# A change to a kernel

A Trainium2 kernel in Tile for eight cores. Each change is traced through the code before it is run; then its result is given, and at the end why.

## The inputs

From the reference program:

~~~python
kernel_name = 'mk_perceiver_d1_seqx_r2_2c8477'
~~~

The reference program's inputs, by name, type and shape, before any split over the cores:

~~~text
x: bfloat16 [1, 512, 512]
ctx_1024: bfloat16 [1, 8192, 512]
L0_xattn_w_sim: bfloat16 [1536]
L0_xattn_b_sim: bfloat16 [1]
L0_xattn_W_qv: bfloat16 [2048, 512]
L0_xattn_b_qv: bfloat16 [512]
L0_attn_Wq: bfloat16 [512, 1024]
L0_attn_bq: bfloat16 [1024]
L0_attn_Wk: bfloat16 [512, 256]
L0_attn_bk: bfloat16 [256]
L0_attn_Wv: bfloat16 [512, 256]
L0_attn_bv: bfloat16 [256]
L0_attn_Wo: bfloat16 [1024, 512]
L0_attn_bo: bfloat16 [512]
L0_ffn_gate_w: bfloat16 [512, 8]
L0_ffn_sh_gate: bfloat16 [512, 1024]
L0_ffn_sh_up: bfloat16 [512, 1024]
L0_ffn_sh_down: bfloat16 [1024, 512]
L0_ffn_rt_gate: bfloat16 [8, 512, 1024]
L0_ffn_rt_up: bfloat16 [8, 512, 1024]
L0_ffn_rt_down: bfloat16 [8, 1024, 512]
~~~

## The kernel

This version passes the check below. Parts that the changes do not touch are left out, as marked.

~~~python
import numpy as np
import concourse.bass as bass
from concourse import mybir
from contextlib import ExitStack
AX = ("core_a", "core_b", "hbm")
GROUPS = [list(range(8))]
BF = mybir.dt.bfloat16
F32 = mybir.dt.float32
I32 = mybir.dt.int32
ACTF = mybir.ActivationFunctionType
ALU = mybir.AluOpType
AXX = mybir.AxisListType.X
CAP = 128
WARM0 = 8
def input_shard_spec():
    return {
        "ctx_1024": (None, AX, None),
        "L0_ffn_rt_gate": (AX, None, None),
        "L0_ffn_rt_up": (AX, None, None),
        "L0_ffn_rt_down": (AX, None, None),
    }
def _consts():
    p = np.arange(128)
    ident = np.eye(128, dtype=np.float32)
# ... lines 25 to 52 left out
def kernel(tc, ins, outs):
# ... lines 54 to 67 left out
    mm = nc.tensor.matmul
    V, A, G = nc.vector, nc.scalar, nc.gpsimd
    st = ExitStack()
    ET = mybir.EngineType
    with st, tc.manual_schedule(engines={ET.PE, ET.Activation, ET.DVE, ET.SP}):
        sb = st.enter_context(tc.sbuf_pool(name="sb", bufs=1))
# ... lines 74 to 79 left out
        def S(name):
            return ps_s.tile([128, 512], F32, name=name, tag="s")
        def T(name, dt=BF):
            return ps_t.tile([128, 1024 if dt == BF else 512], dt, name=name, tag="t")
        def O(name):
            return ps_o.tile([128, 512], F32, name=name, tag="o")
        dma = nc.sync.dma_start
        xt = [p1.tile([128, 512], BF, name=f"xt{c}") for c in range(4)]
        ct = [p1.tile([128, 2, 512], BF, name=f"ct{j}") for j in range(4)]
        cv = ctx.rearrange("(p j) d -> p j d", j=8)
        identt = sb.tile([128, 128], BF, name="identt")
        w12 = sb.tile([12, 128], BF, name="w12")
# ... lines 92 to 100 left out
        wqv = p1.tile([128, 17, 512], BF, name="wqv")
        wv_v = ins["L0_xattn_W_qv"][:, :].rearrange("(c p) n -> p c n", p=128)
        G.memset(wqv[:, 16, :], 0.0)
        xo = sb.tile([64, 512], BF, name="xo")
        w1b = p1.tile([128, 512], BF, name="w1b")
        cf = sb.tile([128, 144], F32, name="cf")
        cbf = sb.tile([128, 528], BF, name="cbf")
# ... lines 108 to 117 left out
        wkk = sb.tile([128, 5, 256], BF, name="wkk")
        wvv = sb.tile([128, 5, 256], BF, name="wvv")
        wq = sb.tile([128, 5, 1024], BF, name="wq")
        wkr = sb.tile([128, 5, 256], BF, name="wkr")
        wqp = sb.tile([128, 5, 1024], BF, name="wqp")
# ... lines 123 to 126 left out
        rope = sb.tile([128, 257], F32, name="rope")
        dma(out=rope[:], in_=c_rope[bass.ds(pid, 1), :, :].rearrange("a p f -> (a p) f"))
        ropv = rope[:, 0:256].rearrange("p (k s t) -> p k s t", k=2, s=2)
        eid = rope[:, 256:257]
        mrow = sb.tile([128, 128], BF, name="mrow")
        dma(out=mrow[:], in_=c_mask[bass.ds(pid, 1), :, :].rearrange("a p f -> (a p) f"))
        gwb = sb.tile([128, 4, 8], BF, name="gwb")
# ... lines 134 to 137 left out
        wo = sb.tile([128, 9, 512], BF, name="wo")
        G.memset(wo[:, 8, :], 0.0)
        shg = sb.tile([128, 4, 1024], BF, name="shg")
        shu = sb.tile([128, 4, 1024], BF, name="shu")
        shd = sb.tile([128, 8, 512], BF, name="shd")
        rtg = sb.tile([128, 4, 1024], BF, name="rtg")
        rtu = sb.tile([128, 4, 1024], BF, name="rtu")
        rtd = sb.tile([128, 8, 512], BF, name="rtd")
        def load_o():
            wo_v = ins["L0_attn_Wo"][:, :].rearrange("(b h g d) n -> h d b g n", b=2, h=2, g=4)
            for hh in range(2):
                for b in range(2):
                    dma(out=wo[64 * hh : 64 * hh + 64, 4 * b : 4 * b + 4, :], in_=wo_v[hh, :, b])
            dma(out=wo[0:1, 8, :], in_=ins["L0_attn_bo"][None, :])
        def load_m(t_, src):
            dma(out=t_[:], in_=src.rearrange("(c p) n -> p c n", p=128))
        ident = identt[:]
# ... lines 155 to 162 left out
        ones = sb.tile([128, 128], BF, name="ones")
        V.memset(ones[:], 1.0)
        wrm = sb.tile([128, 512], BF, name="wrm")
        V.memset(wrm[:], 0.0)
        def warm(n):
            w_ = S("warm")
            for _ in range(n):
                mm(w_[:, 0:512], lhsT=wrm[:, 0:128], rhs=wrm[:], start=True, stop=True)
        warm(WARM0)
        onesd = sb.tile([128, 128], BF, name="onesd")
        V.memset(onesd[:], 1.0 / 512.0)
        onesf = sb.tile([128, 128], F32, name="onesf")
        V.memset(onesf[:], 1.0)
        epst = sb.tile([128, 1], F32, name="epst")
        V.memset(epst[:], 1e-5)
        wf = sb.tile([128, 3, 4], F32, name="wf")
        w2f, w3f = wf[:, 1, :], wf[:, 2, :]
        gwf = sb.tile([128, 4, 8], F32, name="gwf")
        G.tensor_copy(gwf[:], gwb[:])
        e64 = sb.tile([128, 4, 64], BF, name="e64")
        G.memset(e64[:], 0.0)
        for c in range(4):
            G.tensor_copy(e64[:, c, 16 * c : 16 * c + 16], e16)
        def rstd(out, var, P):
            A.activation(out, var, ACTF.Ln, bias=epst[0:P, :])
            A.activation(out, out, ACTF.Exp, scale=-0.5)
        def ln_stat(src, P, name):
            b6 = wk.tile([P, 6], F32, name=name + "_b6", tag="b6")
            mv = sb.tile([P, 2], F32, name=name + "_mv")
            rs = sb.tile([P, 1], F32, name=name + "_rs")
            V.bn_stats(b6[:], src)
            V.bn_aggr(mv[:], b6[:])
            return mv, rs
        def ln_rs(st_, P=128):
            rstd(st_[1][:], st_[0][:, 1:2], P)
        def ln_norm(dst, src, st_):
            V.tensor_scalar(dst, src, st_[0][:, 0:1], st_[1][:, 0:1], op0=ALU.subtract, op1=ALU.mult)
        hc = [p1.tile([128, 512], BF, name=f"hc{c}") for c in range(4)]
        gT = [p1.tile([128, 4, 256], BF, name=f"gT{h}") for h in range(2)]
        cT = [p1.tile([128, 4, 512], BF, name=f"cT{h}") for h in range(2)]
        def ctx_transpose(j2, pool, engs):
            dst = cT[j2 // 2][:, :, (j2 % 2) * 256 : (j2 % 2) * 256 + 256]
            for q_ in range(2):
                t = pool[0].tile([128, 1024], BF, name="ctp", tag=pool[1])
                for d_ in range(2):
                    for jj in range(2):
                        nc.tensor.transpose(t[:, (d_ * 2 + jj) * 128 : (d_ * 2 + jj + 1) * 128], ct[j2][:, jj, (2 * q_ + d_) * 128 : (2 * q_ + d_) * 128 + 128], ident)
                engs[q_](dst[:, 2 * q_ : 2 * q_ + 2], t[:, 0:512].rearrange("p (d k) -> p d k", d=2))
        def hc_transpose(h):
            for q_ in range(2):
                t = (ps_o if h else ps_s).tile([128, 1024], BF, name="htp", tag="o" if h else "s")
# ... lines 214 to 223 left out
        nmh = sb.tile([128, 4, 2], F32, name="nmh")
        negm = sb.tile([128, 4], F32, name="negm")
        lsum = sb.tile([128, 4], F32, name="lsum")
        lsh = sb.tile([128, 4, 2], F32, name="lsh")
        sts, pts, pTs = {}, {}, {}
        def smax(c, h):
            V.tensor_reduce(nmh[:, c, h : h + 1], sts[c, h][:], axis=AXX, op=ALU.max, negate=True)
        def smm(c, h, red=True):
            s = sts[c, h] = O("s") if c == 2 else S("s")
            for dc in range(4):
                mm(s[:], lhsT=gT[c // 2][:, dc, (c % 2) * 128 : (c % 2) * 128 + 128], rhs=cT[h][:, dc, :], start=(dc == 0), stop=(dc == 3))
            if red:
                smax(c, h)
        def sexp(c):
            V.tensor_tensor(negm[:, c : c + 1], nmh[:, c, 0:1], nmh[:, c, 1:2], op=ALU.min)
            pts[c] = [wk.tile([128, 512], BF, name=f"pt{h}", tag=f"pt{h}") for h in range(2)]
            for h in range(2):
                A.activation(pts[c][h][:], sts[c, h][:], ACTF.Exp, bias=negm[:, c : c + 1], accum_out=lsh[:, c, h : h + 1])
        def ptrans(c):
            pTs[c] = []
            for h, eng in ((0, V.tensor_copy), (1, A.copy)):
                tp = T("ptp")
                for j in range(4):
                    nc.tensor.transpose(tp[:, j * 128 : j * 128 + 128], pts[c][h][:, j * 128 : j * 128 + 128], ident)
                pT = wk.tile([128, 4, 128], BF, name=f"pT{h}", tag=f"pT{h}", bufs=3)
                eng(pT[:].rearrange("p a b -> p (a b)"), tp[:, 0:512])
                pTs[c].append(pT)
        def pv(c, sl=slice(0, 512)):
            o = O("o")
            for j in range(8):
                mm(o[:, 0 : sl.stop - sl.start], lhsT=pTs[c][j // 4][:, j % 4, :], rhs=ct[j // 2][:, j % 2, sl], start=(j == 0), stop=(j == 7))
            return o
        a1 = sb.tile([128, 4], F32, name="a1")
        def a1_dot(c):
            junk = wk.tile([128, 512], BF, name="junk", tag="junk")
            V.scalar_tensor_tensor(junk[:], hc[c][:], 1.0, w1b[:], op0=ALU.mult, op1=ALU.mult, accum_out=a1[:, c : c + 1])
        wqb = sb.tile([128, 8], BF, name="wqb")
        wob = sb.tile([128, 9], BF, name="wob")
        wqs = sb.tile([128, 8], F32, name="wqs")
        wos = sb.tile([128, 9], F32, name="wos")
        def fold_rows(w, n, name, after=None):
            f = p1.tile([128, n, 128], F32, name=name)
            if after is not None:
                G.tensor_copy(f[:, 0, 0:1], after)
            for j in range(0, n, 4):
                e = min(j + 4, n)
                G.tensor_tensor(f[:, j:e], w[:, j:e, 0:128], w[:, j:e, 128:256], op=ALU.add)
                for d in (256, 384):
                    G.tensor_tensor(f[:, j:e], f[:, j:e], w[:, j:e, d : d + 128], op=ALU.add)
            for d in (64, 32):
                G.tensor_tensor(f[:, :, 0:d], f[:, :, 0:d], f[:, :, d : 2 * d], op=ALU.add)
            return f
        def row_sum(k):
            junk = wk.tile([128, 512], BF, name="junka", tag="junka")
            A.activation(junk[:], wo[:, k, :], ACTF.Copy, accum_out=wos[:, k : k + 1])
        def reorder_q(b, h, eng):
            eng(
                wqp[:, :, b * 512 : b * 512 + 512].rearrange("p k (g h d) -> p k h g d", g=4, h=2)[:, :, h],
                wq[:, :, b * 512 + h * 256 : b * 512 + h * 256 + 256].rearrange("p k (g d) -> p k g d", g=4),
            )
        fq = fold_rows(wqv[:, 4:12, :], 8, "fq")
# ... lines 285 to 322 left out
        msend = sb.tile([128, 4], F32, name="msend")
        V.tensor_scalar_mul(msend[:], negm[:], -1.0)
        mall = sb.tile([128, 8, 4], F32, name="mall")
# ... lines 326 to 328 left out
        V.tensor_copy(wo[0:1, 0, 0:1], mall[0:1, 0, 0:1])
        mg = sb.tile([128, 4], F32, name="mg")
        V.tensor_reduce(mg[:], mall[:].rearrange("p r c -> p c r"), axis=AXX, op=ALU.max)
        wgt = sb.tile([128, 4], F32, name="wgt")
# ... lines 333 to 339 left out
        osA = p1.tile([128, 3, 516], BF, name="osA")
        osB = p1.tile([128, 1, 516], BF, name="osB")
        V.tensor_tensor(lsum[:], lsh[:, :, 0], lsh[:, :, 1], op=ALU.add)
        lw = sb.tile([128, 4], F32, name="lw")
        V.tensor_tensor(lw[:], lsum[:], wgt[:], op=ALU.mult)
        V.tensor_scalar_mul(osA[:, 0, 0:512], o0[:], wgt[:, 0:1])
        for os_, sl in ((osA, slice(0, 3)), (osB, slice(3, 4))):
# ... lines 347 to 350 left out
        a1_dot(0)
        o1 = pv(1)
        ptrans(3)
        a1_dot(1)
        a1_dot(2)
        a1_dot(3)
        M = sb.tile([128, 4], F32, name="M")
        V.tensor_tensor(M[:], mg[:], a1[:], op=ALU.add)
        mx1 = sb.tile([128, 1], F32, name="mx1")
        V.tensor_reduce(mx1[:], M[:], axis=AXX, op=ALU.max)
        ln_rs(so, 64)
        V.tensor_reduce(wqs[:], fq[:, :, 0:32], axis=AXX, op=ALU.add)
        V.tensor_scalar_mul(wqb[:], wqs[:], 1.0 / 512.0)
        A.activation(osA[:, 1, 0:512], o1[:], ACTF.Copy, scale=wgt[:, 1:2])
        o2 = pv(2)
        V.tensor_scalar_mul(osA[:, 2, 0:512], o2[:], wgt[:, 2:3])
        tm = T("mxT", F32)
        nc.tensor.transpose(tm[0:1, 0:128], mx1[:], identf)
        o3a = pv(3, slice(0, 256))
        o3b = pv(3, slice(256, 512))
        mxp = sb.tile([128, 1], F32, name="mxp")
        G.memset(mxp[:], 0.0)
        V.tensor_reduce(mxp[0:1, :], tm[0:1, 0:128], axis=AXX, op=ALU.max)
        hco = sb.tile([64, 512], BF, name="hco")
# ... lines 375 to 377 left out
        fT = sb.tile([128, 17, 64], BF, name="fT")
        G.memset(fT[:, 16, :], 1.0)
        tT = T("hcoT")
        for dc in range(4):
# ... lines 382 to 385 left out
        nmx = sb.tile([128, 1], F32, name="nmx")
        V.tensor_scalar_mul(nmx[:], t[:, 0:1], -1.0)
        eb = sb.tile([128, 4], BF, name="eb")
        A.activation(eb[:], M[:], ACTF.Exp, bias=nmx[:, 0:1])
        mps = O("mps")
        x1ps = O("x1ps")
        def mean1(stop):
            for k in range(4, 12):
                mm(mps[:, 0:64], lhsT=wqb[:, k - 4 : k - 3].to_broadcast([128, 128]), rhs=fT[:, k, :], start=False, stop=(stop and k == 11), skip_group_check=True)
# ... lines 395 to 398 left out
        def x1_part(ks, last=False):
            for k in ks:
                for n in range(4):
                    mm(x1ps[:, n * 64 : n * 64 + 64], lhsT=wqv[:, k, n * 128 : n * 128 + 128], rhs=fT[:, k, :], start=False, stop=(last and k == 11), skip_group_check=True)
        reorder_q(0, 0, A.copy)
        reorder_q(0, 1, A.copy)
        orA = p1.tile([128, 3, 516], BF, name="orA")
        orB = p1.tile([128, 1, 516], BF, name="orB")
        with tc.collective(replica_groups=GROUPS, shared_outs=[orA[:], orB[:]], sems=2) as cc:
            SZ = {"S": 8, "R": 8, "q": 16}
            incA = cc.remote_dma_broadcast_einops(orA[:], osA[:], remote_sem=cc.sems[0], rearrange="R (S q) c f -> S (R q) c f", sizes=SZ)
            incB = cc.remote_dma_broadcast_einops(orB[:], osB[:], remote_sem=cc.sems[1], rearrange="R (S q) c f -> S (R q) c f", sizes=SZ)
            cc.wait_inc(cc.sems[0], incA, acquire=[orA[:]])
            cc.wait_inc(cc.sems[1], incB, acquire=[orB[:]])
        x1_part([16, 0, 1])
        t = T("hb", F32)
        for dc in range(4):
            for c in range(4):
                mm(t[:, dc : dc + 1], lhsT=hc[c][:, dc * 128 : dc * 128 + 128], rhs=eb[:, c : c + 1], start=(c == 0), stop=(c == 3))
        for c in range(4):
            mm(t[:, 4:5], lhsT=ones[:], rhs=eb[:, c : c + 1], start=(c == 0), stop=(c == 3))
        re = sb.tile([128, 1], F32, name="re")
        V.reciprocal(re[:], t[:, 4:5])
        hcbar = sb.tile([128, 4], F32, name="hcbar")
        V.tensor_scalar_mul(hcbar[:], t[:, 0:4], re[:, 0:1])
        G.tensor_tensor(fT[:, 12:16, :], fT[:, 0:4, :], hcbar[:].unsqueeze(2).to_broadcast([128, 4, 64]), op=ALU.mult)
        hqp = [T("hq", F32), S("hq3")]
        rl = sb.tile([128, 64], F32, name="rl")
        def hq_mm(cs):
            for c in cs:
                or_ = orB[:, 0] if c == 3 else orA[:, c]
                hq = hqp[c // 3]
                for u_ in range(2):
                    mm(hq[:, 256 + 16 * c : 272 + 16 * c], lhsT=or_[:, 512 + u_ : 513 + u_].to_broadcast([128, 128]), rhs=e16, start=(u_ == 0), stop=(u_ == 1))
                for dc in range(4):
                    mm(hq[:, dc * 64 + c * 16 : dc * 64 + c * 16 + 16], lhsT=or_[:, dc * 128 : dc * 128 + 128], rhs=e16, start=True, stop=True)
        def hq_norm(n_, h):
            sl = slice(48, 64) if h else slice(0, 48)
            w_ = sl.stop - sl.start
            hqv = hqp[h][:, 0:256].rearrange("p (d t) -> p d t", d=4)
            if n_ == 0:
                V.reciprocal(rl[:, sl], hqp[h][:, 256 + sl.start : 256 + sl.stop])
            elif n_ == 1:
                V.tensor_tensor(fT[:, 4:8, sl], hqv[:, :, sl], rl[:, sl].unsqueeze(1).to_broadcast([128, 4, w_]), op=ALU.mult)
            else:
                V.tensor_tensor(fT[:, 8:12, sl], fT[:, 4:8, sl], fT[:, 0:4, sl], op=ALU.mult)
        hq_mm((0, 1, 2))
        hq_mm((3,))
        for n_ in range(3):
            for h in range(2):
                hq_norm(n_, h)
        fo = fold_rows(wo[:, 0:4, :], 4, "fo", orB[:, 0, 0:1])
        x1_part([2, 3])
        x1_part([12, 13, 14, 15])
        warm(2)
        x1b = sb.tile([128, 256], BF, name="x1b")
        A.copy(x1b[:], x1ps[:, 0:256])
        for dc in range(4):
            mm(mps[:, 0:64], lhsT=onesd[:], rhs=x1b[:, dc * 64 : dc * 64 + 64], start=(dc == 0), stop=False, skip_group_check=True)
        A.copy(shg[0:1, 2, 0:1], orB[0:1, 0, 0:1])
        dma(out=shg[:, 2:4], in_=shg_v[:, 2:4])
        load_m(shu, ins["L0_ffn_sh_up"][:, :])
        row_sum(4)
        row_sum(5)
        mean_s = sb.tile([128, 64], F32, name="mean_s")
        x1_part(range(4, 8))
        x1_part(range(8, 10))
        mean1(True)
        A.copy(mean_s[:], mps[:, 0:64])
        row_sum(6)
        x1_part(range(10, 12), True)
        def rs_cols(d, name, nw):
            sq = sb.tile([128, 256], BF, name=name + "sq")
            V.tensor_tensor(sq[:], d[:].rearrange("p c t -> p (c t)"), d[:].rearrange("p c t -> p (c t)"), op=ALU.mult)
            t = T(name + "st", F32)
            warm(2)
            for dc in range(4):
                mm(t[:, 0:64], lhsT=onesd[:], rhs=sq[:, dc * 64 : dc * 64 + 64], start=(dc == 0), stop=(dc == 3))
            warm(nw)
            rs = sb.tile([128, 64], F32, name=name + "rs")
            rstd(rs[:], t[:, 0:64], 128)
            return rs[:].unsqueeze(1).to_broadcast([128, 4, 64])
        d1 = sb.tile([128, 4, 64], F32, name="d1")
        V.tensor_tensor(d1[:], x1ps[:, 0:256].rearrange("p (c t) -> p c t", c=4), mean_s[:].unsqueeze(1).to_broadcast([128, 4, 64]), op=ALU.subtract)
        rs1 = rs_cols(d1, "l1", 1)
        x1s = sb.tile([128, 256], F32, name="x1s")
        A.copy(x1s[:], x1ps[:, 0:256])
        row_sum(7)
        row_sum(8)
        reorder_q(1, 0, V.tensor_copy)
        reorder_q(1, 1, V.tensor_copy)
        x1T = sb.tile([128, 5, 64], BF, name="x1T")
        G.memset(x1T[:, 4, :], 1.0)
        V.tensor_tensor(x1T[:, 0:4, :], d1[:], rs1, op=ALU.mult)
        V.tensor_reduce(wos[:, 0:4], fo[:, :, 0:32], axis=AXX, op=ALU.add)
        G.tensor_scalar_mul(wob[:], wos[:], 1.0 / 512.0)
        ks = wkk[:].rearrange("p k (h two r) -> p (k h) two r", two=2, r=32)
# ... lines 496 to 498 left out
        KO = [4, 0, 1, 2, 3]
        kps = [O("kps"), T("kps1", F32)]
        qrp_ = [S("qrp0"), S("qrp1")]
        qps_ = [S("qps0"), S("qps1")]
        def k_mm(kcs):
            for r, w_ in ((0, wkk), (1, wkr)):
                for b in range(2):
                    for kc in kcs:
                        mm(kps[r][:, b * 64 : b * 64 + 64], lhsT=w_[:, kc, b * 128 : b * 128 + 128], rhs=x1T[:, kc, :], start=(kc == 4 and b == 0), stop=(kc == 3), skip_group_check=True)
        def q_mm(kcs):
            for b in range(2):
                for g in range(4):
                    for kc in kcs:
                        mm(qps_[b][:, g * 64 : g * 64 + 64], lhsT=wqp[:, kc, (b * 4 + g) * 128 : (b * 4 + g) * 128 + 128], rhs=x1T[:, kc, :], start=(kc == 4 and g == 0), stop=(kc == 3), skip_group_check=True)
        k_mm((4,))
        q_mm((4,))
        k_mm(range(4))
        ksend = sb.tile([128, 2, 64], BF, name="ksend")
        vsend = sb.tile([64, 256], BF, name="vsend")
        k1_ = sb.tile([128, 2, 64], F32, name="k1_")
        k2_ = sb.tile([128, 2, 64], F32, name="k2_")
        kv_ = [kp[:, 0:128].rearrange("p (b t) -> p b t", b=2) for kp in kps]
        V.tensor_tensor(k1_[:], kv_[0], ropv[:, 0, 0, :].unsqueeze(1).to_broadcast([128, 2, 64]), op=ALU.mult)
        V.tensor_tensor(k2_[:], kv_[1], ropv[:, 0, 1, :].unsqueeze(1).to_broadcast([128, 2, 64]), op=ALU.mult)
        V.tensor_tensor(ksend[:], k1_[:], k2_[:], op=ALU.add)
        qb = sb.tile([128, 2, 4, 2, 4, 16], BF, name="qb")
        G.memset(qb[:], 0.0)
        qs = sb.tile([128, 2, 256], BF, name="qs")
        qc = sb.tile([128, 2, 256], BF, name="qc")
        q_mm(range(4))
        vps = O("vps")
        def v_mm(ns):
            for n_ in ns:
                mm(vps[0:64, 0:256], lhsT=x1T[:, KO[n_], :], rhs=wvv[:, KO[n_], :], start=(n_ == 0), stop=(n_ == 4))
        for b in range(2):
            for dst, r in ((qc, 0), (qs, 1)):
                V.tensor_tensor(dst[:, b].rearrange("p (g t) -> p g t", g=4), qps_[b][:, 0:256].rearrange("p (g t) -> p g t", g=4), ropv[:, 1, r, :].unsqueeze(1).to_broadcast([128, 4, 64]), op=ALU.mult)
# ... lines 536 to 541 left out
        kall = sb.tile([128, 8, 128], BF, name="kall")
        vall = sb.tile([128, 4, 256], BF, name="vall")
# ... lines 544 to 548 left out
        def at_a(c):
            n = (c + 1) * 128
            for b in range(2):
                s = sat[c, b] = S("sa")
                mm(s[:, c * 128 : n], lhsT=expd, rhs=mrow[:], start=True, stop=False, skip_group_check=True)
                mm(s[:, 0:n], lhsT=qb[:, b, c].rearrange("p h g q -> p (h g q)"), rhs=kview[:, b, 0 : c + 1], start=False, stop=True, skip_group_check=True)
# ... lines 555 to 563 left out
        ot = sb.tile([128, 2, 4, 64], BF, name="ot")
# ... lines 565 to 567 left out
        la0 = [sb.tile([128, 2], F32, name=f"la0_{c}") for c in range(2)]
        def at_b(c):
            n = (c + 1) * 128
            pat[c] = [wk.tile([128, 512], BF, name=f"p_{b}", tag=f"p_{b}", bufs=3) for b in range(2)]
            nms = []
            for b in range(2):
                nm = wk.tile([128, 1], F32, name="nm", tag="nm", bufs=4)
# ... lines 575 to 581 left out
        def at_n(c):
            n = (c + 1) * 128
            V.reciprocal(la0[c][:], la0[c][:])
            for b in range(2):
                V.tensor_scalar_mul(pat[c][b][:, 0:n], pat[c][b][:, 0:n], la0[c][:, b : b + 1])
        def at_c(c):
            n = (c + 1) * 128
            PTt[c] = []
            for b in range(2):
                tp = T("ptt")
                PT = wk.tile([128, 4, 128], BF, name=f"PT{b}", tag=f"PT{b}", bufs=3)
# ... lines 593 to 599 left out
                PTt[c].append(PT)
        def at_d(c, av, la, c0, w_):
            for b in range(2):
                for hh in range(2):
                    sl = slice(64 * hh, 64 * hh + 64)
                    for dst, is_l in ((la, True), (av, False)) if la is not None else ((av, False),):
                        dv = dst[sl, 0 : 8 * w_].rearrange("p (b g c q) -> p b c g q", b=2, g=4, q=16)[:, b, c - c0]
                        for k in range(c + 1):
                            rhs = PTt[c][b][:, k, hh * 64 : hh * 64 + 64].rearrange("p (g q) -> p g q", g=4)
                            lhsT = ones[:, 0:64] if is_l else vall[:, k, (2 * b + hh) * 64 : (2 * b + hh) * 64 + 64]
                            mm(dv, lhsT=lhsT, rhs=rhs, start=(k == 0), stop=(k == c), skip_group_check=True)
        rla = sb.tile([128, 256], F32, name="rla")
# ... lines 612 to 634 left out
        warm(3)
        x2ps = S("x2ps")
# ... lines 637 to 641 left out
        g1 = sb.tile([128, 4, 64], F32, name="g1")
# ... lines 643 to 648 left out
        d2 = sb.tile([128, 4, 64], F32, name="d2")
        V.tensor_tensor(d2[:], x2ps[:, 0:256].rearrange("p (c t) -> p c t", c=4), g1[:], op=ALU.add)
        es1.close()
        p3 = st.enter_context(tc.sbuf_pool(name="p3", bufs=1, reuse_waits="tile"))
        rs2 = rs_cols(d2, "l2", 4)
        xnb = p3.tile([128, 4, 64], BF, name="xnb")
        for h_ in range(2):
            V.tensor_tensor(xnb[:, 2 * h_ : 2 * h_ + 2], d2[:, 2 * h_ : 2 * h_ + 2], rs2[:, 0:2], op=ALU.mult)
        xnf = p3.tile([128, 4, 64], F32, name="xnf")
        G.tensor_tensor(xnf[:], d2[:], rs2, op=ALU.mult)
        A.preload_act_table_set("silu_and_others")
        xrow = [p3.tile([64, 256], BF, name=f"xrow{h_}") for h_ in range(2)]
        for h_ in range(2):
            t = T("xnr")
            for dc in range(2):
                nc.tensor.transpose(t[0:64, dc * 128 : dc * 128 + 128], xnb[:, 2 * h_ + dc, :], ident)
            V.tensor_copy(xrow[h_][:], t[0:64, 0:256])
        sg, su = O("sg"), O("su")
        def shared_in(ps_, w_, i0, i1):
            for i in range(i0, i1):
                for dc in range(4):
                    mm(ps_[:, i * 64 : i * 64 + 64], lhsT=w_[:, dc, i * 128 : i * 128 + 128], rhs=xnb[:, dc, :], start=(dc == 0), stop=(dc == 3))
        lg = S("lg")
        for dc in range(4):
            mm(lg[0:64, 0:8], lhsT=xnf[:, dc, :], rhs=gwf[:, dc, :], start=(dc == 0), stop=(dc == 3))
        shared_in(sg, shg, 0, 8)
        shared_in(su, shu, 0, 4)
        x2b = p3.tile([128, 256], BF, name="x2b")
        x2s = p3.tile([128, 256], F32, name="x2s")
        x2lo = p3.tile([128, 256], BF, name="x2lo")
        x2row = p3.tile([64, 512], F32, name="x2row")
        lgs = p3.tile([64, 8], F32, name="lgs")
        V.tensor_copy(lgs[:], lg[0:64, 0:8])
        mx8 = p3.tile([64, 8], F32, name="mx8")
        V.max(mx8[:], lgs[:])
        ix8 = p3.tile([64, 8], mybir.dt.uint32, name="ix8")
        V.max_index(ix8[:], mx8[:], lgs[:])
        route = p3.tile([64, 4], BF, name="route")
        G.memset(route[:], 0.0)
        rsc = p3.tile([64, 1], F32, name="rsc")
        A.activation(rsc[:], mx8[:, 0:1], ACTF.Tanh, scale=0.5)
        V.tensor_copy(route[:, 0:1], ix8[:, 0:1])
        V.tensor_scalar(route[:, 1:2], rsc[:], 0.5, 0.5, op0=ALU.mult, op1=ALU.add)
# ... lines 692 to 694 left out
        xall = [p3.tile([128, 4, 256], BF, name=f"xall{h_}") for h_ in range(2)]
        rall = p3.tile([128, 4, 4], BF, name="rall")
# ... lines 697 to 702 left out
        def shared_down(i0, i1):
            for i in range(i0, i1):
                for h in range(2):
                    mm(fb[h][0:64, 0:256], lhsT=sact[:, i, :], rhs=shd[:, i, h * 256 : h * 256 + 256], start=(i == 0), stop=False, skip_group_check=True)
        sth = p3.tile([128, 512], F32, name="sth")
        A.activation(sth[:], sg[:], ACTF.Silu)
        xr = S("xr")
        for dc in range(4):
# ... lines 711 to 714 left out
        for h_ in range(2):
            dma(out=rtd[:, 4 * h_ : 4 * h_ + 4], in_=rtd_v[:, 4 * h_ : 4 * h_ + 4])
        A.copy(x2row[:], xr[0:64, :])
        msk = p3.tile([128, 4], BF, name="msk")
        V.tensor_scalar(msk[:], rall[:, :, 0], eid, None, op0=ALU.is_equal)
        big = p3.tile([128, 4], BF, name="big")
        V.tensor_scalar(big[:], rall[:, :, 0], eid, 4096.0, op0=ALU.not_equal, op1=ALU.mult)
        scr = p3.tile([128, 4], F32, name="scr")
# ... lines 723 to 730 left out
        cnti = p3.tile([1, 1], I32, name="cnti")
        pos = p3.tile([128, 4], F32, name="pos")
        def dispatch(k, pool, mid, before_xs, after_xs):
            sel = pool.tile([128, 4, CAP], BF, name=f"sel{k}", tag=f"sel{min(k, 1)}")
            if k:
                pk = pool.tile([128, 4], F32, name=f"pk{k}", tag=f"pk{min(k, 1)}")
# ... lines 737 to 739 left out
            sels = pool.tile([128, 4, CAP], BF, name=f"sels{k}", tag=f"sels{min(k, 1)}")
# ... lines 741 to 749 left out
            xsT = [pool.tile([128, 2, CAP], BF, name=f"xsT{k}_{h}", tag=f"xsT{min(k, 1)}_{h}") for h in range(2)]
# ... lines 751 to 753 left out
            actT = [pool.tile([128, 2, CAP], BF, name=f"actT{k}_{i}", tag=f"actT{min(k, 1)}_{i}") for i in range(4)]
            yp = [O("yp"), T("yp", F32)]
            def down(i2):
                for i in range(2):
                    I = i2 * 2 + i
                    for h in range(2):
                        mm(yp[h][0:CAP, 0:256], lhsT=actT[i2][:, i, :], rhs=rtd[:, I, h * 256 : h * 256 + 256], start=(I == 0), stop=(I == 7))
            for i2 in range(4):
                g, u = S("g"), S("u")
                for t_, w_ in ((g, rtg), (u, rtu)):
                    for i in range(2):
                        for dc in range(4):
                            I = i2 * 2 + i
                            mm(t_[:, i * CAP : i * CAP + CAP], lhsT=w_[:, dc, I * 128 : I * 128 + 128], rhs=xsT[dc // 2][:, dc % 2, :], start=(dc == 0), stop=(dc == 3))
                gv, uv = g[:, 0 : 2 * CAP], u[:, 0 : 2 * CAP]
                th = pool.tile([128, 2 * CAP], F32, name=f"th{k}_{i2}", tag=f"th{min(k, 1)}_{i2}")
# ... lines 770 to 776 left out
                if i2 == 2:
# ... lines 778 to 780 left out
                    selT = pool.tile([128, 4, 128], BF, name=f"selT{k}", tag=f"selT{min(k, 1)}")
# ... lines 782 to 784 left out
            y = pool.tile([128, 512], BF, name=f"y{k}", tag=f"y{min(k, 1)}")
# ... lines 786 to 788 left out
        sact = p3.tile([128, 8, 64], BF, name="sact")
        oh8 = p3.tile([128, 4, 8], BF, name="oh8")
        def before_xs():
            V.tensor_tensor(sact[:].rearrange("p a b -> p (a b)"), sth[:], su[:], op=ALU.mult)
        def after_xs():
            V.tensor_tensor(oh8[:], iota[:, 0:8].unsqueeze(1).to_broadcast([128, 4, 8]), rall[:, :, 0:1].to_broadcast([128, 4, 8]), op=ALU.is_equal)
            fb.extend([O("fb0"), S("fb1")])
            shared_down(0, 1)
        def nop():
            pass
        def mid():
            shared_down(1, 2)
            t = S("cnt")
            for c in range(4):
                mm(t[0:1, 0:8], lhsT=ones[:, 0:1], rhs=oh8[:, c, :], start=(c == 0), stop=(c == 3))
            V.tensor_reduce(cnti[:], t[0:1, 0:8], axis=AXX, op=ALU.max)
        selT, y = dispatch(0, p3, mid, before_xs, after_xs)
        shared_down(2, 3)
        psd = [p3.tile([128, 2, 512], BF, name=f"psd{h}") for h in range(2)]
        def unpermute(selT_, y_, add):
            for c in range(4):
                for h, eng in ((0, V.tensor_copy), (1, A.copy)):
                    sl = slice(256 * h, 256 * h + 256)
                    pp = T("pp", F32) if h else S("pp")
                    mm(pp[:, 0:256], lhsT=selT_[0:CAP, c, :], rhs=y_[0:CAP, sl], start=True, stop=True)
                    dst = psd[c // 2][:, c % 2, sl]
                    if add:
                        V.tensor_tensor(dst, dst, pp[:, 0:256], op=ALU.add)
                    else:
                        eng(dst, pp[:, 0:256])
        unpermute(selT, y, False)
        prv = [p3.tile([128, 2, 512], BF, name=f"prv{h}") for h in range(2)]
        def exchange_partials():
            with tc.collective(replica_groups=GROUPS, shared_outs=[prv[0][:], prv[1][:]], sems=2) as cc:
                SZ = {"S": 8, "R": 8, "q": 16}
                incs = [cc.remote_dma_broadcast_einops(prv[h][:], psd[h][:], remote_sem=cc.sems[h], rearrange="R (S q) c f -> S (R q) c f", sizes=SZ) for h in range(2)]
                for h in range(2):
                    cc.wait_inc(cc.sems[h], incs[h], acquire=[prv[h][:]])
        exchange_partials()
        shared_down(3, 8)
        fsend = [p3.tile([64, 256], BF, name=f"fsend{h}") for h in range(2)]
        fin = [[p3.tile([128, 2, 256], BF, name=f"fin{h}_{g}") for g in range(2)] for h in range(2)]
        base = p3.tile([64, 2, 256], F32, name="base")
        def finish(again):
# ... lines 833 to 844 left out
            PC = [(h, g) for h in range(2) for g in range(2)]
# ... lines 846 to 861 left out
~~~

## The check

Each version is built for the chip and then run in the instruction-level simulator with its race detector on. The run must end, and the outputs must be finite and agree with the reference within bounds. A version can fail by a data race, a semaphore race, a deadlock, NaN or inf, wrong values, a read of memory that it has not written, or a refusal by the build. The simulator fills memory that was never written with NaN and refuses most reads of bytes that still belong to an earlier tile. Tile gives a tile its slot at its first write; tiles of one tag take their slots in the order in which the code first writes them, while other ready work may be reordered; a deadlock over slots is found when the kernel is built.

## Change 1, to the kernel above

~~~diff
--- before.py
+++ after.py
@@ -257,9 +257,9 @@
         def a1_dot(c):
             junk = wk.tile([128, 512], BF, name="junk", tag="junk")
             V.scalar_tensor_tensor(junk[:], hc[c][:], 1.0, w1b[:], op0=ALU.mult, op1=ALU.mult, accum_out=a1[:, c : c + 1])
-        wqb = sb.tile([128, 8], BF, name="wqb")
+        wqb = sb.tile([128, 12], BF, name="wqb")
         wob = sb.tile([128, 9], BF, name="wob")
-        wqs = sb.tile([128, 8], F32, name="wqs")
+        wqs = sb.tile([128, 12], F32, name="wqs")
         wos = sb.tile([128, 9], F32, name="wos")
         def fold_rows(w, n, name, after=None):
             f = p1.tile([128, n, 128], F32, name=name)
@@ -273,9 +273,11 @@
             for d in (64, 32):
                 G.tensor_tensor(f[:, :, 0:d], f[:, :, 0:d], f[:, :, d : 2 * d], op=ALU.add)
             return f
-        def row_sum(k):
+        def row_sum(w, k, dst):
             junk = wk.tile([128, 512], BF, name="junka", tag="junka")
-            A.activation(junk[:], wo[:, k, :], ACTF.Copy, accum_out=wos[:, k : k + 1])
+            A.activation(junk[:], w[:, k, :], ACTF.Copy, accum_out=dst)
+        def wo_sum(k):
+            row_sum(wo, k, wos[:, k : k + 1])
         def reorder_q(b, h, eng):
             eng(
                 wqp[:, :, b * 512 : b * 512 + 512].rearrange("p k (g h d) -> p k h g d", g=4, h=2)[:, :, h],
@@ -326,6 +328,8 @@
         with tc.collective(replica_groups=GROUPS, shared_outs=[mall[:]], sems=1) as cc:
             inc = cc.remote_dma_broadcast_einops(mall[:], msend[:], remote_sem=cc.sems[0], repeat="R p f -> S p R f")
             cc.wait_inc(cc.sems[0], inc, acquire=[mall[:]])
+        a1_dot(0)
+        a1_dot(1)
         V.tensor_copy(wo[0:1, 0, 0:1], mall[0:1, 0, 0:1])
         mg = sb.tile([128, 4], F32, name="mg")
         V.tensor_reduce(mg[:], mall[:].rearrange("p r c -> p c r"), axis=AXX, op=ALU.max)
@@ -348,10 +352,10 @@
             G.tensor_copy(os_[:, :, 512], lw[:, sl])
             G.tensor_tensor(os_[:, :, 513], lw[:, sl], os_[:, :, 512], op=ALU.subtract)
         so = ln_stat(xo[:], 64, "lo")
-        a1_dot(0)
+        for k in (12, 13, 14):
+            row_sum(wqv, k, wqs[:, k - 4 : k - 3])
         o1 = pv(1)
         ptrans(3)
-        a1_dot(1)
         a1_dot(2)
         a1_dot(3)
         M = sb.tile([128, 4], F32, name="M")
@@ -359,14 +363,17 @@
         mx1 = sb.tile([128, 1], F32, name="mx1")
         V.tensor_reduce(mx1[:], M[:], axis=AXX, op=ALU.max)
         ln_rs(so, 64)
-        V.tensor_reduce(wqs[:], fq[:, :, 0:32], axis=AXX, op=ALU.add)
-        V.tensor_scalar_mul(wqb[:], wqs[:], 1.0 / 512.0)
+        V.tensor_reduce(wqs[:, 0:8], fq[:, :, 0:32], axis=AXX, op=ALU.add)
         A.activation(osA[:, 1, 0:512], o1[:], ACTF.Copy, scale=wgt[:, 1:2])
+        row_sum(wqv, 15, wqs[:, 11:12])
+        for k in range(3):
+            wo_sum(k)
         o2 = pv(2)
         V.tensor_scalar_mul(osA[:, 2, 0:512], o2[:], wgt[:, 2:3])
+        V.tensor_scalar_mul(wqb[:], wqs[:], 1.0 / 512.0)
+        o3a = pv(3, slice(0, 256))
         tm = T("mxT", F32)
         nc.tensor.transpose(tm[0:1, 0:128], mx1[:], identf)
-        o3a = pv(3, slice(0, 256))
         o3b = pv(3, slice(256, 512))
         mxp = sb.tile([128, 1], F32, name="mxp")
         G.memset(mxp[:], 0.0)
@@ -389,9 +396,9 @@
         A.activation(eb[:], M[:], ACTF.Exp, bias=nmx[:, 0:1])
         mps = O("mps")
         x1ps = O("x1ps")
-        def mean1(stop):
-            for k in range(4, 12):
-                mm(mps[:, 0:64], lhsT=wqb[:, k - 4 : k - 3].to_broadcast([128, 128]), rhs=fT[:, k, :], start=False, stop=(stop and k == 11), skip_group_check=True)
+        def mean1(ks, stop=False):
+            for k in ks:
+                mm(mps[:, 0:64], lhsT=wqb[:, k - 4 : k - 3].to_broadcast([128, 128]), rhs=fT[:, k, :], start=False, stop=(stop and k == ks[-1]), skip_group_check=True)
         first = True
         for n in range(4):
             mm(x1ps[:, n * 64 : n * 64 + 64], lhsT=xo[:, n * 128 : n * 128 + 128], rhs=ident[0:64, 0:64], start=first, stop=False, skip_group_check=True)
@@ -399,7 +406,10 @@
         def x1_part(ks, last=False):
             for k in ks:
                 for n in range(4):
-                    mm(x1ps[:, n * 64 : n * 64 + 64], lhsT=wqv[:, k, n * 128 : n * 128 + 128], rhs=fT[:, k, :], start=False, stop=(last and k == 11), skip_group_check=True)
+                    mm(x1ps[:, n * 64 : n * 64 + 64], lhsT=wqv[:, k, n * 128 : n * 128 + 128], rhs=fT[:, k, :], start=False, stop=(last and k == ks[-1]), skip_group_check=True)
+        x1_part([16, 0, 1, 2, 3])
+        x1b = sb.tile([128, 256], BF, name="x1b")
+        A.copy(x1b[:], x1ps[:, 0:256])
         reorder_q(0, 0, A.copy)
         reorder_q(0, 1, A.copy)
         orA = p1.tile([128, 3, 516], BF, name="orA")
@@ -410,18 +420,6 @@
             incB = cc.remote_dma_broadcast_einops(orB[:], osB[:], remote_sem=cc.sems[1], rearrange="R (S q) c f -> S (R q) c f", sizes=SZ)
             cc.wait_inc(cc.sems[0], incA, acquire=[orA[:]])
             cc.wait_inc(cc.sems[1], incB, acquire=[orB[:]])
-        x1_part([16, 0, 1])
-        t = T("hb", F32)
-        for dc in range(4):
-            for c in range(4):
-                mm(t[:, dc : dc + 1], lhsT=hc[c][:, dc * 128 : dc * 128 + 128], rhs=eb[:, c : c + 1], start=(c == 0), stop=(c == 3))
-        for c in range(4):
-            mm(t[:, 4:5], lhsT=ones[:], rhs=eb[:, c : c + 1], start=(c == 0), stop=(c == 3))
-        re = sb.tile([128, 1], F32, name="re")
-        V.reciprocal(re[:], t[:, 4:5])
-        hcbar = sb.tile([128, 4], F32, name="hcbar")
-        V.tensor_scalar_mul(hcbar[:], t[:, 0:4], re[:, 0:1])
-        G.tensor_tensor(fT[:, 12:16, :], fT[:, 0:4, :], hcbar[:].unsqueeze(2).to_broadcast([128, 4, 64]), op=ALU.mult)
         hqp = [T("hq", F32), S("hq3")]
         rl = sb.tile([128, 64], F32, name="rl")
         def hq_mm(cs):
@@ -443,55 +441,54 @@
             else:
                 V.tensor_tensor(fT[:, 8:12, sl], fT[:, 4:8, sl], fT[:, 0:4, sl], op=ALU.mult)
         hq_mm((0, 1, 2))
+        for n_ in range(3):
+            hq_norm(n_, 0)
+        t = T("hb", F32)
+        for dc in range(4):
+            for c in range(4):
+                mm(t[:, dc : dc + 1], lhsT=hc[c][:, dc * 128 : dc * 128 + 128], rhs=eb[:, c : c + 1], start=(c == 0), stop=(c == 3))
+        for c in range(4):
+            mm(t[:, 4:5], lhsT=ones[:], rhs=eb[:, c : c + 1], start=(c == 0), stop=(c == 3))
+        re = sb.tile([128, 1], F32, name="re")
+        V.reciprocal(re[:], t[:, 4:5])
+        hcbar = sb.tile([128, 4], F32, name="hcbar")
+        V.tensor_scalar_mul(hcbar[:], t[:, 0:4], re[:, 0:1])
+        G.tensor_tensor(fT[:, 12:16, :], fT[:, 0:4, :], hcbar[:].unsqueeze(2).to_broadcast([128, 4, 64]), op=ALU.mult)
         hq_mm((3,))
         for n_ in range(3):
-            for h in range(2):
-                hq_norm(n_, h)
-        fo = fold_rows(wo[:, 0:4, :], 4, "fo", orB[:, 0, 0:1])
-        x1_part([2, 3])
-        x1_part([12, 13, 14, 15])
-        warm(2)
-        x1b = sb.tile([128, 256], BF, name="x1b")
-        A.copy(x1b[:], x1ps[:, 0:256])
+            hq_norm(n_, 1)
         for dc in range(4):
             mm(mps[:, 0:64], lhsT=onesd[:], rhs=x1b[:, dc * 64 : dc * 64 + 64], start=(dc == 0), stop=False, skip_group_check=True)
+        warm(2)
+        for k in (7, 8):
+            wo_sum(k)
         A.copy(shg[0:1, 2, 0:1], orB[0:1, 0, 0:1])
         dma(out=shg[:, 2:4], in_=shg_v[:, 2:4])
         load_m(shu, ins["L0_ffn_sh_up"][:, :])
-        row_sum(4)
-        row_sum(5)
-        mean_s = sb.tile([128, 64], F32, name="mean_s")
-        x1_part(range(4, 8))
-        x1_part(range(8, 10))
-        mean1(True)
-        A.copy(mean_s[:], mps[:, 0:64])
-        row_sum(6)
-        x1_part(range(10, 12), True)
-        def rs_cols(d, name, nw):
-            sq = sb.tile([128, 256], BF, name=name + "sq")
-            V.tensor_tensor(sq[:], d[:].rearrange("p c t -> p (c t)"), d[:].rearrange("p c t -> p (c t)"), op=ALU.mult)
-            t = T(name + "st", F32)
-            warm(2)
-            for dc in range(4):
-                mm(t[:, 0:64], lhsT=onesd[:], rhs=sq[:, dc * 64 : dc * 64 + 64], start=(dc == 0), stop=(dc == 3))
-            warm(nw)
-            rs = sb.tile([128, 64], F32, name=name + "rs")
-            rstd(rs[:], t[:, 0:64], 128)
-            return rs[:].unsqueeze(1).to_broadcast([128, 4, 64])
-        d1 = sb.tile([128, 4, 64], F32, name="d1")
-        V.tensor_tensor(d1[:], x1ps[:, 0:256].rearrange("p (c t) -> p c t", c=4), mean_s[:].unsqueeze(1).to_broadcast([128, 4, 64]), op=ALU.subtract)
-        rs1 = rs_cols(d1, "l1", 1)
-        x1s = sb.tile([128, 256], F32, name="x1s")
-        A.copy(x1s[:], x1ps[:, 0:256])
-        row_sum(7)
-        row_sum(8)
         reorder_q(1, 0, V.tensor_copy)
         reorder_q(1, 1, V.tensor_copy)
+        x1_part(range(4, 8))
+        mean1(range(4, 8))
+        x1_part(range(8, 10))
+        mean1(range(8, 16), True)
+        wo_sum(3)
+        mean_s = sb.tile([128, 64], F32, name="mean_s")
+        A.copy(mean_s[:], mps[:, 0:64])
+        x1_part(range(10, 16), True)
+        d1b = sb.tile([128, 4, 64], BF, name="d1b")
+        d1 = sb.tile([128, 4, 64], F32, name="d1")
+        for dst in (d1b, d1):
+            V.tensor_tensor(dst[:], x1ps[:, 0:256].rearrange("p (c t) -> p c t", c=4), mean_s[:].unsqueeze(1).to_broadcast([128, 4, 64]), op=ALU.subtract)
+            if dst is d1b:
+                sq1 = sb.tile([128, 4, 64], BF, name="sq1")
+                V.tensor_tensor(sq1[:], d1b[:], d1b[:], op=ALU.mult)
+        warm(2)
+        st1 = T("l1st", F32)
+        x1s = sb.tile([128, 256], F32, name="x1s")
         x1T = sb.tile([128, 5, 64], BF, name="x1T")
         G.memset(x1T[:, 4, :], 1.0)
-        V.tensor_tensor(x1T[:, 0:4, :], d1[:], rs1, op=ALU.mult)
-        V.tensor_reduce(wos[:, 0:4], fo[:, :, 0:32], axis=AXX, op=ALU.add)
-        G.tensor_scalar_mul(wob[:], wos[:], 1.0 / 512.0)
+        stdb = sb.tile([128, 64], BF, name="stdb")
+        rs1 = sb.tile([128, 64], F32, name="rs1")
         ks = wkk[:].rearrange("p k (h two r) -> p (k h) two r", two=2, r=32)
         kd = wkr[:].rearrange("p k (h two r) -> p (k h) two r", two=2, r=32)
         G.tensor_scalar_mul(kd[:, :, 0, :], ks[:, :, 1, :], -1.0)
@@ -500,39 +497,57 @@
         kps = [O("kps"), T("kps1", F32)]
         qrp_ = [S("qrp0"), S("qrp1")]
         qps_ = [S("qps0"), S("qps1")]
-        def k_mm(kcs):
-            for r, w_ in ((0, wkk), (1, wkr)):
-                for b in range(2):
-                    for kc in kcs:
-                        mm(kps[r][:, b * 64 : b * 64 + 64], lhsT=w_[:, kc, b * 128 : b * 128 + 128], rhs=x1T[:, kc, :], start=(kc == 4 and b == 0), stop=(kc == 3), skip_group_check=True)
-        def q_mm(kcs):
+        def xin(kc):
+            return d1b[:, kc, :] if kc < 4 else stdb[:]
+        def k_mm(r, kcs):
+            w_ = (wkk, wkr)[r]
             for b in range(2):
-                for g in range(4):
-                    for kc in kcs:
-                        mm(qps_[b][:, g * 64 : g * 64 + 64], lhsT=wqp[:, kc, (b * 4 + g) * 128 : (b * 4 + g) * 128 + 128], rhs=x1T[:, kc, :], start=(kc == 4 and g == 0), stop=(kc == 3), skip_group_check=True)
-        k_mm((4,))
-        q_mm((4,))
-        k_mm(range(4))
+                for kc in kcs:
+                    mm(kps[r][:, b * 64 : b * 64 + 64], lhsT=w_[:, kc, b * 128 : b * 128 + 128], rhs=xin(kc), start=(kc == 0 and b == 0), stop=(kc == 4), skip_group_check=True)
+        def q_mm(b, kcs):
+            for g in range(4):
+                for kc in kcs:
+                    mm(qps_[b][:, g * 64 : g * 64 + 64], lhsT=wqp[:, kc, (b * 4 + g) * 128 : (b * 4 + g) * 128 + 128], rhs=xin(kc), start=(kc == 0 and g == 0), stop=(kc == 4), skip_group_check=True)
+        k_mm(0, range(4))
+        for dc in range(4):
+            mm(st1[:, 0:64], lhsT=onesd[:], rhs=sq1[:, dc, :], start=(dc == 0), stop=(dc == 3))
+        A.activation(rs1[:], st1[:, 0:64], ACTF.Ln, bias=epst[:])
+        A.activation(stdb[:], rs1[:], ACTF.Exp, scale=0.5)
+        A.activation(rs1[:], rs1[:], ACTF.Exp, scale=-0.5)
+        k_mm(1, range(4))
+        q_mm(0, range(4))
+        k_mm(0, (4,))
+        k_mm(1, (4,))
+        q_mm(0, (4,))
+        q_mm(1, range(5))
+        rr = sb.tile([128, 2, 2, 64], F32, name="rr")
+        def rope_rs(k):
+            V.tensor_tensor(rr[:, k], ropv[:, k], rs1[:].unsqueeze(1).to_broadcast([128, 2, 64]), op=ALU.mult)
+        rope_rs(0)
+        G.tensor_tensor(x1T[:, 0:4, :], d1[:], rs1[:].unsqueeze(1).to_broadcast([128, 4, 64]), op=ALU.mult)
+        A.copy(x1s[:], x1ps[:, 0:256])
+        for k in range(4, 7):
+            wo_sum(k)
         ksend = sb.tile([128, 2, 64], BF, name="ksend")
         vsend = sb.tile([64, 256], BF, name="vsend")
         k1_ = sb.tile([128, 2, 64], F32, name="k1_")
         k2_ = sb.tile([128, 2, 64], F32, name="k2_")
         kv_ = [kp[:, 0:128].rearrange("p (b t) -> p b t", b=2) for kp in kps]
-        V.tensor_tensor(k1_[:], kv_[0], ropv[:, 0, 0, :].unsqueeze(1).to_broadcast([128, 2, 64]), op=ALU.mult)
-        V.tensor_tensor(k2_[:], kv_[1], ropv[:, 0, 1, :].unsqueeze(1).to_broadcast([128, 2, 64]), op=ALU.mult)
+        V.tensor_tensor(k1_[:], kv_[0], rr[:, 0, 0, :].unsqueeze(1).to_broadcast([128, 2, 64]), op=ALU.mult)
+        V.tensor_tensor(k2_[:], kv_[1], rr[:, 0, 1, :].unsqueeze(1).to_broadcast([128, 2, 64]), op=ALU.mult)
+        rope_rs(1)
         V.tensor_tensor(ksend[:], k1_[:], k2_[:], op=ALU.add)
         qb = sb.tile([128, 2, 4, 2, 4, 16], BF, name="qb")
         G.memset(qb[:], 0.0)
         qs = sb.tile([128, 2, 256], BF, name="qs")
         qc = sb.tile([128, 2, 256], BF, name="qc")
-        q_mm(range(4))
         vps = O("vps")
         def v_mm(ns):
             for n_ in ns:
                 mm(vps[0:64, 0:256], lhsT=x1T[:, KO[n_], :], rhs=wvv[:, KO[n_], :], start=(n_ == 0), stop=(n_ == 4))
         for b in range(2):
             for dst, r in ((qc, 0), (qs, 1)):
-                V.tensor_tensor(dst[:, b].rearrange("p (g t) -> p g t", g=4), qps_[b][:, 0:256].rearrange("p (g t) -> p g t", g=4), ropv[:, 1, r, :].unsqueeze(1).to_broadcast([128, 4, 64]), op=ALU.mult)
+                V.tensor_tensor(dst[:, b].rearrange("p (g t) -> p g t", g=4), qps_[b][:, 0:256].rearrange("p (g t) -> p g t", g=4), rr[:, 1, r, :].unsqueeze(1).to_broadcast([128, 4, 64]), op=ALU.mult)
             v_mm((3, 4) if b else (0, 1, 2))
             mm(qrp_[b][:, 0:256], lhsT=ident, rhs=qc[:, b, :], start=True, stop=False)
             mm(qrp_[b][:, 0:256], lhsT=rotm, rhs=qs[:, b, :], start=False, stop=True)
@@ -632,6 +647,7 @@
         V.tensor_tensor(ott[:, :, 32:64], avp[:, 0:256].rearrange("p (bg t) -> p bg t", t=32), rla[:].rearrange("p (bg t) -> p bg t", t=32), op=ALU.mult)
         for c, av in ((1, av1), (0, av0)):
             A.copy(ott[:, :, 16 * c : 16 * c + 16], av[:, 0:128].rearrange("p (bg t) -> p bg t", t=16))
+        G.tensor_scalar_mul(wob[:], wos[:], 1.0 / 512.0)
         warm(3)
         x2ps = S("x2ps")
         mps2 = O("mps2")
@@ -646,23 +662,36 @@
             for n in range(4):
                 mm(x2ps[:, n * 64 : n * 64 + 64], lhsT=wo[:, (k + 8) % 9, n * 128 : n * 128 + 128], rhs=rhs, start=first, stop=(k == 8), skip_group_check=True)
                 first = False
+        warm(2)
+        x2v = x2ps[:, 0:256].rearrange("p (c t) -> p c t", c=4)
+        d2b = sb.tile([128, 4, 64], BF, name="d2b")
+        for h_ in range(2):
+            sl = slice(2 * h_, 2 * h_ + 2)
+            V.tensor_tensor(d2b[:, sl], x2v[:, sl], g1[:, sl], op=ALU.add)
+        sq2 = sb.tile([128, 4, 64], BF, name="sq2")
+        V.tensor_tensor(sq2[:], d2b[:], d2b[:], op=ALU.mult)
         d2 = sb.tile([128, 4, 64], F32, name="d2")
-        V.tensor_tensor(d2[:], x2ps[:, 0:256].rearrange("p (c t) -> p c t", c=4), g1[:], op=ALU.add)
+        V.tensor_tensor(d2[:], x2v, g1[:], op=ALU.add)
         es1.close()
         p3 = st.enter_context(tc.sbuf_pool(name="p3", bufs=1, reuse_waits="tile"))
-        rs2 = rs_cols(d2, "l2", 4)
-        xnb = p3.tile([128, 4, 64], BF, name="xnb")
-        for h_ in range(2):
-            V.tensor_tensor(xnb[:, 2 * h_ : 2 * h_ + 2], d2[:, 2 * h_ : 2 * h_ + 2], rs2[:, 0:2], op=ALU.mult)
-        xnf = p3.tile([128, 4, 64], F32, name="xnf")
-        G.tensor_tensor(xnf[:], d2[:], rs2, op=ALU.mult)
-        A.preload_act_table_set("silu_and_others")
         xrow = [p3.tile([64, 256], BF, name=f"xrow{h_}") for h_ in range(2)]
         for h_ in range(2):
             t = T("xnr")
             for dc in range(2):
-                nc.tensor.transpose(t[0:64, dc * 128 : dc * 128 + 128], xnb[:, 2 * h_ + dc, :], ident)
-            V.tensor_copy(xrow[h_][:], t[0:64, 0:256])
+                nc.tensor.transpose(t[0:64, dc * 128 : dc * 128 + 128], d2b[:, 2 * h_ + dc, :], ident)
+            A.copy(xrow[h_][:], t[0:64, 0:256])
+        st2 = O("l2st")
+        for dc in range(4):
+            mm(st2[0:64, 64:65], lhsT=sq2[:, dc, :], rhs=onesd[:, 0:1], start=(dc == 0), stop=(dc == 3))
+        for dc in range(4):
+            mm(st2[:, 0:64], lhsT=onesd[:], rhs=sq2[:, dc, :], start=(dc == 0), stop=(dc == 3))
+        rsk = p3.tile([64, 1], F32, name="rsk")
+        rs2 = p3.tile([128, 64], F32, name="rs2")
+        A.activation(rsk[:], st2[0:64, 64:65], ACTF.Ln, bias=epst[0:64, :])
+        A.activation(rs2[:], st2[:, 0:64], ACTF.Ln, bias=epst[:])
+        A.activation(rsk[:], rsk[:], ACTF.Exp, scale=-0.5)
+        A.activation(rs2[:], rs2[:], ACTF.Exp, scale=-0.5)
+        xnb = p3.tile([128, 4, 64], BF, name="xnb")
         sg, su = O("sg"), O("su")
         def shared_in(ps_, w_, i0, i1):
             for i in range(i0, i1):
@@ -670,7 +699,8 @@
                     mm(ps_[:, i * 64 : i * 64 + 64], lhsT=w_[:, dc, i * 128 : i * 128 + 128], rhs=xnb[:, dc, :], start=(dc == 0), stop=(dc == 3))
         lg = S("lg")
         for dc in range(4):
-            mm(lg[0:64, 0:8], lhsT=xnf[:, dc, :], rhs=gwf[:, dc, :], start=(dc == 0), stop=(dc == 3))
+            mm(lg[0:64, 0:8], lhsT=d2[:, dc, :], rhs=gwf[:, dc, :], start=(dc == 0), stop=(dc == 3))
+        warm(2)
         shared_in(sg, shg, 0, 8)
         shared_in(su, shu, 0, 4)
         x2b = p3.tile([128, 256], BF, name="x2b")
@@ -682,13 +712,18 @@
         mx8 = p3.tile([64, 8], F32, name="mx8")
         V.max(mx8[:], lgs[:])
         ix8 = p3.tile([64, 8], mybir.dt.uint32, name="ix8")
-        V.max_index(ix8[:], mx8[:], lgs[:])
         route = p3.tile([64, 4], BF, name="route")
         G.memset(route[:], 0.0)
-        rsc = p3.tile([64, 1], F32, name="rsc")
-        A.activation(rsc[:], mx8[:, 0:1], ACTF.Tanh, scale=0.5)
+        z = p3.tile([64, 2], F32, name="z")
+        V.tensor_scalar(z[:, 0:1], mx8[:, 0:1], rsk[:, 0:1], -80.0, op0=ALU.mult, op1=ALU.max)
+        A.activation(z[:, 1:2], z[:, 0:1], ACTF.Exp, scale=-1.0)
+        A.preload_act_table_set("silu_and_others")
+        V.max_index(ix8[:], mx8[:], lgs[:])
         V.tensor_copy(route[:, 0:1], ix8[:, 0:1])
-        V.tensor_scalar(route[:, 1:2], rsc[:], 0.5, 0.5, op0=ALU.mult, op1=ALU.add)
+        V.tensor_tensor(xnb[:], d2b[:], rs2[:].unsqueeze(1).to_broadcast([128, 4, 64]), op=ALU.mult)
+        V.tensor_scalar_add(z[:, 1:2], z[:, 1:2], 1.0)
+        V.reciprocal(z[:, 1:2], z[:, 1:2])
+        V.tensor_scalar(route[:, 1:2], z[:, 1:2], rsk[:, 0:1], None, op0=ALU.mult)
         V.tensor_tensor(x2s[:], x2ps[:, 0:256], x1s[:], op=ALU.add)
         A.copy(x2b[:], x2s[:])
         V.tensor_tensor(x2lo[:], x2s[:], x2b[:], op=ALU.subtract)
~~~

### Trace

1. The hunks in order.
   - `wqb`, `wqs` grow from 8 to 12 columns.
   - `row_sum` takes a source and a destination; `wo_sum` wraps it.
   - `a1_dot(0)` and `a1_dot(1)` move up behind the first collective.
   - ACT gains row sums of `wqv` 12 to 15 and of `wo` 0 to 2; `tm` (tag t) moves behind `o3a` (tag o).
   - `mean1` takes a chunk list and the stop of `x1_part` falls on `ks[-1]`; `x1b` moves ahead of the second collective; `hb` (tag t) moves behind `hq`.
   - `fo` goes, and `wos` comes from `wo_sum` alone.
   - The first norm is factored: `d1b`, `sq1`, `st1`, `stdb`, `rs1`, `rr`. K and Q matmuls read `d1b` and `stdb`; the copy of `x1ps` into `x1s` moves later.
   - `wob` moves behind `ott`.
   - The second norm is factored: `d2b`, `sq2`, `st2` (tag o), `rsk`, `rs2`; `xrow` carries `d2b`; `lg` reads `d2`; `rs_cols` and `xnf` go.
   - The score uses `z`; the write of `xnb` moves into the routing block.

2. Row sums. `wqs[:, k - 4 : k - 3]` for k = 12, 13, 14 writes columns 8, 9, 10, and `wqs[:, 11:12]` takes k = 15. `V.tensor_reduce(wqs[:, 0:8], ...)` fills the rest, so all 12 are written before `V.tensor_scalar_mul(wqb[:], wqs[:], 1.0 / 512.0)`. For `wos`, the calls cover 0, 1, 2, then 7, 8, then 3, then 4, 5, 6: nine of nine before the moved `wob`. The `load_o()` call lies in left-out lines, as do the loads of `wqv` and `w1b`; no finding rests on them.

3. x1 and its mean. `x1_part` runs over 16, 0–3, then 4–7, 8–9 and 10–15, so all 17 chunks enter once. `x1b` is copied after 16 and 0–3, and `mean1` adds 4–7 and 8–15 through `wqb` columns 0 to 11. No chunk is missing or doubled in the mean. `stop` falls on `ks[-1]` = 15 in both groups. The sums close.

4. Does `kps` wait on a slot that cannot come free? If the o tag has two slots, they hold `x1ps` and then `mps`. `k_mm(0, range(4))` now first-writes `O("kps")` before `A.copy(x1s[:], x1ps[:, 0:256])`, and that copy sits on ACT behind `A.activation(rs1[:], st1[:, 0:64], ...)`, which needs PE matmuls behind `k_mm`. Reusing the `x1ps` slot would close a cycle. However, `A.copy(mean_s[:], mps[:, 0:64])` has already released `mps`. Slots come from a free pool, not a rotation: the passing code holds `fb1` on tag s while further s tiles (`cnt` and the `pp` tiles) come and go. `kps` can therefore take the `mps` slot, and `vps` takes that of `x1ps` after the copy. No cycle.

5. K and Q groups. With b = 0, kc = 0, `start` clears the bank's bits. With b = 1, kc = 0, `start` is false and the bits at columns 64–127 are clear, so that matmul overwrites. Later chunks add. This is the idiom that the Trainium skill's PSUM page allows for disjoint columns: one clearing matmul per bank and quadrant. The kc = 4 term adds the bias row times `stdb`, and `rr` multiplies by `rs1`; since std times rs is 1, the bias is restored. `x1T[:, 0:4]` is written by `G.tensor_tensor(x1T[:, 0:4, :], d1[:], ...)`, SBUF only, before `v_mm`.

6. `st2` holds two groups in one bank. The column-64 group ends at dc = 3 before the second group's `start`. The PSUM page says such a start clears bits, not data, so column 64 stays readable for `rsk`. Closed.

7. Space. `sb` gains about 2 KiB (`rr` 1024 bytes, `d1b` and `d2b` 512 each, `stdb` 128, less one 256-byte `rs`). `p1` loses 2048 bytes with `fo`, and `p3` loses `xnf`. Growth is small, so no total is formed.

8. Second norm, who writes what. `d2b` is written by VectorE in two halves before the transposes into `xnr`. `d2` is written before `lg`. `rsk` and `rs2` come from `st2`. `z[:, 0:1]` is written before the Exp, and `z[:, 1:2]` before the add, reciprocal and multiply. Raw logits give the same argmax because `rsk` is positive. Whether column 1 of `route` scales the expert input, as folding `rsk` into it requires, is decided in the left-out part of `dispatch`.

9. `xnb`. The old code wrote it directly behind `rs2`, in `V.tensor_tensor(xnb[:, 2 * h_ : 2 * h_ + 2], ...)`, ahead of the matmuls. The new code only declares it there: `xnb = p3.tile([128, 4, 64], BF, name="xnb")`. The code then goes on to `lg`, `warm(2)`, `shared_in(sg, shg, 0, 8)` and `shared_in(su, shu, 0, 4)`. Is there a write of `xnb` before these calls?

10. Run `shared_in(sg, shg, 0, 8)`. At i = 0, dc = 0 it issues `mm(ps_[:, 0:64], lhsT=w_[:, 0, 0:128], rhs=xnb[:, 0, :], start=True)`. In the middle, i = 4, dc = 2 reads `xnb[:, 2, :]`; the last trip, i = 7, dc = 3, reads `xnb[:, 3, :]`. The `su` call reads all four chunks again for i = 0 to 3. The only write is `V.tensor_tensor(xnb[:], d2b[:], rs2[:].unsqueeze(1)...)`, which stands after `V.max_index` and `V.tensor_copy(route[:, 0:1], ix8[:, 0:1])`, below both calls. `shared_in` is an ordinary Python function that emits its matmuls when called, not a deferred body.

11. Could the dependency tracking repair this? Dependencies come from access history in the order in which the code issues accesses. At the 48 matmuls (32 plus 16) `xnb` has no earlier writer, so there is nothing to wait for; the later VectorE write can only be ordered behind those reads. PE is in the `manual_schedule` set besides, so its order is the written one. A tile also gets its slot at its first write, so at the read `xnb` has no bytes of its own: any bytes there are unwritten or left from `p1` tiles released by `es1.close()`. This does not close.

12. Remaining places. `hb` is first written in the code after the `hq_norm(n_, 0)` reads, and `l1st` and `kps1` follow released tiles. `o3a` needs the slot of `o1`, freed by an ACT instruction that depends on nothing later on PE. `warm(2)` before `shared_in` takes a tag s slot while `x2ps` and `lg` are live; both are freed by VectorE work that needs no later PE instruction. No second fault is certain.

13. Weighing. The read of `xnb` before its only write is present on every schedule and on every core. If such a read were let through, the NaN fill would spread into `sg`, but the read itself is met first. A refusal at build, or a wait for a slot never assigned, is a less likely way for the same fault to appear. The forecast is a read of a tile that has not been written.

Verdict before the run: it reads memory that it has not written, or goes out of bounds (chance of passing: 4 in 100).

### Result

The version read memory that it had not written, or went out of bounds.

~~~text
concourse.bass_interp.WorkerFailure: Worker process crashed during simulation: 1 (exit code 1), 2 (exit code 1), 3 (exit code 1), 4 (exit code 1), 5 (exit code 1), 6 (exit code 1), 7 (exit code 1), 8 (exit code 1)
Worker 1 raised RuntimeError: Attempt to read data for sbuf tensor xnb_1211 (id: 184) accessed memory that's potentially conflicting with
- xt1_117 (line 87, id: 7)
(The other workers' errors are in this exception's `raised`, and on stderr.)
~~~

## Trying a fix

Steps 9 to 11 found this fault. `xnb_1211` is the tile read by the two `shared_in` calls. The bytes that it conflicts with belong to `xt1_117`, a `p1` tile made at line 87. The repair must trace the calls behind the write; PE's own order stays unchanged.

~~~diff
--- before.py
+++ after.py
@@ -702,6 +702,4 @@
             mm(lg[0:64, 0:8], lhsT=d2[:, dc, :], rhs=gwf[:, dc, :], start=(dc == 0), stop=(dc == 3))
         warm(2)
-        shared_in(sg, shg, 0, 8)
-        shared_in(su, shu, 0, 4)
         x2b = p3.tile([128, 256], BF, name="x2b")
         x2s = p3.tile([128, 256], F32, name="x2s")
@@ -722,4 +720,6 @@
         V.tensor_copy(route[:, 0:1], ix8[:, 0:1])
         V.tensor_tensor(xnb[:], d2b[:], rs2[:].unsqueeze(1).to_broadcast([128, 4, 64]), op=ALU.mult)
+        shared_in(sg, shg, 0, 8)
+        shared_in(su, shu, 0, 4)
         V.tensor_scalar_add(z[:, 1:2], z[:, 1:2], 1.0)
         V.reciprocal(z[:, 1:2], z[:, 1:2])
~~~

All 48 matmuls now have the VectorE write of `xnb` as an earlier writer. Between the old and new places no PE instruction stands, and that write needs nothing from PE beyond `lg` and `st2`, so no cycle appears. No tile is added. The remaining risk is a second fault that the crash hid: wrong values, if the left-out part of `dispatch` does not scale the expert input by `route` column 1. That seems unlikely. Chance of passing: 83 in 100.

The patched version passed the check.

The pass confirms the cause and, within the check, settles the doubt about the left-out `dispatch`; the patched version was not run on a chip. The patch cures the fault. Writing `xnb` behind `rs2`, as the first kernel did, would also put a writer ahead of these reads; that was not run. "needs nothing from PE beyond `lg` and `st2`" is false: the write reads `d2b`, made from `x2ps`, though that stands earlier.

## Why change 1 failed

The rule is the check's stated one: the simulator refuses most reads of bytes that still belong to an earlier tile, and it refused this one. A tile takes its slot at its first write, and the dependency tracking makes a read wait only for a write issued before it. The first kernel was protected by writing `xnb` before `shared_in`.

A chip would be harmed: in this order the matmuls multiply leftover bytes, and `sg` and `su` are wrong.

The trace in hindsight. The forecast was right, and steps 9 to 11 decided it. Step 11 also foresaw bytes "left from `p1` tiles released by `es1.close()`". One clause of step 12 is false for the failing version: `x2ps` is last read, in the printed lines, by the `x2s` add, which stands on VectorE behind the write of `xnb`. By step 11 that write is ordered behind the `shared_in` reads, and these come after `warm(2)` on PE. Of the two tiles that step 12 names, `lg` alone is freed by work that needs no later PE instruction. The NaN fill that step 13 supposed is not what the message shows, since it names bytes of an earlier tile.

Step 4 rested on a guess of two o slots, and step 8 left the scaling in `dispatch` open. The patched version differs from the failing one only in the place of the two calls and passed, so those doubts close for the simulator: the slot order of `kps`, the `stdb` bias term, the `wos` sums and the score folded with `rsk`. Space closes too, since the failing version was built and reached simulation.

To carry over. When a change moves the write of a tile, as here behind the routing work, list every call that reads it, including calls of local functions defined earlier, and check that each that needs the values of that write is issued below its new place.
